# A change to a kernel

A Trainium2 kernel in raw Bass. Each change is traced through the code before it is run; then its result is given, and at the end why.

## The inputs

The reference program's inputs, by name, type and shape:

~~~text
x: float32 [16, 256, 512]
ctx_2048: float32 [16, 256, 512]
g_xattn: float32 [2]
g_ffn: float32 [2]
L0_xattn_ssm_kernel: float32 [32, 512]
L0_xattn_D: float32 [32]
L0_ffn_sim_matrix: float32 [512, 32]
L0_ffn_gates: float32 [32]
L0_ffn_w_q: float32 [32, 64, 512]
L0_ffn_w_k: float32 [32, 64, 512]
L0_ffn_w_v: float32 [32, 64, 512]
L0_ffn_o_weights: float32 [32, 64, 512]
L1_ffn_w_router: float32 [512, 8]
L1_ffn_w_fc: float32 [8, 512, 512]
L1_ffn_w_proj: float32 [8, 512, 512]
~~~

## The kernel

This version passes the check below. Parts that the changes do not touch are left out, as marked.

~~~python
import numpy as np
from contextlib import ExitStack
import concourse.bass as bass
from concourse import mybir
F32 = mybir.dt.float32
F32R = mybir.dt.float32r
I32 = mybir.dt.int32
U32 = mybir.dt.uint32
ALU = mybir.AluOpType
ACT = mybir.ActivationFunctionType
AX = mybir.AxisListType
P = 128
B, T, C = 16, 256, 512
TH = T // P
CB = C // P
# ... lines 16 to 24 left out
E1 = 8
UNITS = B * TH
TILES9 = 2 * UNITS + E1 - 1
ROW = C + 4
# ... lines 29 to 31 left out
def ap(view, offset, dims):
    return bass.AP(view.tensor, view.offset + offset, [list(view.ap[0])] + [list(d) for d in dims])
class Chain:
    def __init__(self, sem, eng):
        self.sem, self.eng, self.n = sem, eng, 0
    def inc(self, instruction):
        instruction.then_inc(self.sem, 1)
        self.n += 1
        return self.n
    def wait(self, count=None):
        self.eng.wait_ge(self.sem, self.n if count is None else count)
    def link(self, instruction):
        self.inc(instruction)
        self.wait()
# ... lines 46 to 79 left out
def pipelined(eng, count, lag, step, tail=0):
# ... lines 81 to 101 left out
def _build(nc, a, out, whole):
    def sem(name, ctx=whole):
        return ctx.enter_context(nc.semaphore(name))
    def sb(ctx, name, shape, dt=F32):
        return ctx.enter_context(nc.sbuf_tensor(name, shape, dt))[:]
    def pb(ctx, name, shape, dt=F32):
        return ctx.enter_context(nc.psum_tensor(name, shape, dt))[:]
# ... lines 109 to 116 left out
    ident = sb(whole, "ident", [P, P])
    gates = sb(whole, "gates", [P, 4])
# ... lines 119 to 123 left out
    XN = sb(whole, "XN", [P, UNITS, ROW])
    def x_rows(b):
        return [ap(XN, (TH * b + th) * ROW, [[1, C]]) for th in range(TH)]
    with ExitStack() as era1:
        QT = sb(era1, "QT", [P, H0 * HALF * CB * B8 * HD0])
        HSTEP, HALFSTEP, BLKSTEP = HALF * CB * B8 * HD0, CB * B8 * HD0, B8 * HD0
# ... lines 130 to 134 left out
        with ExitStack() as st:
# ... lines 136 to 145 left out
            s_x = [sem(f"s_x{i}", st) for i in range(2)]
            s_q, s_tr, s_ev, s_dve, s_mv, s_rs, s_std, s_kp, s_skip, s_kps, s_g = [sem(n, st) for n in (
                "s_q", "s_tr", "s_ev", "s_dve", "s_mv", "s_rs", "s_std", "s_kp", "s_skip", "s_kps", "s_g")]
            block = st.enter_context(nc.Block())
            @block.sync
            def _(sp):
                def load(b, u):
                    sp.dma_start(ap(XN, TH * b * ROW, [[ROW, TH], [1, C]]), a["x"][b].rearrange("(th p) c -> p th c", p=P)).then_inc(s_x[u], 16)
                load(0, 0)
                load(1, 1)
                sp.dma_start(kp, a["kern_pad"]).then_inc(s_kp, 16)
                sp.dma_start(skip, a["skip"].rearrange("(h o) -> h o", o=1)).then_inc(s_kp, 16)
                sp.dma_start(gates_raw, a["g"].partition_broadcast(P)).then_inc(s_g, 16)
                with sp.Fori(1, B // 2) as i:
                    for u in range(2):
                        sp.wait_ge(s_x[u], 16 * i)
                        load(2 * i + u, u)
                sp.wait_ge(s_skip, 1)
                sp.dma_start(KP, kp).then_inc(s_kps, 16)
                sp.wait_ge(s_kps, 16)
            @block.vector
            def _(dve):
# ... lines 168 to 171 left out
                def root(b, u, i):
                    dve.wait_ge(s_std, b + 1)
                    dve.wait_ge(s_q, b + 1)
                    return scale_steps(dve, chain, mv[u][:, :, 1], std[u], work[u], rstd[u], EPS, mv[u][:, :, 0], shift[u])
# ... lines 176 to 187 left out
            def _(pool):
                pool.memset(eps, EPS).then_inc(s_eps, 1)
                pool.memset(ident, 0.0).then_inc(s_ident, 1)
                pool.wait_ge(s_ident, 1)
                pool.affine_select(out=ident, in_=ident, compare_op=ALU.not_equal, fill=1.0, base=0,
                                   pattern=[[-1, P]], channel_multiplier=1).then_inc(s_ident, 1)
            @block.scalar
            def _(act):
# ... lines 196 to 198 left out
                def norm(b, u, i):
                    act.wait_ge(s_rs, b + 1)
                    act.wait_ge(s_tr, b + 1)
                    for th, row in enumerate(x_rows(b)):
                        n = act.activation(qt[u][:, th, :], row, ACT.Identity, scale=rstd[u][:, th:th + 1], bias=shift[u][:, th:th + 1])
                    n.then_inc(s_q, 1)
                def root(b, u, i):
                    act.wait_ge(s_mv, b + 1)
                    act.activation(std[u], mv[u][:, :, 1], ACT.Sqrt, bias=eps).then_inc(s_std, 1)
# ... lines 208 to 219 left out
            def _(pe):
                pe.wait_ge(s_ident, 2)
                pe.sem_inc(s_tr, 2)
                pe.sem_inc(s_q, 2)
                pe.sem_inc(s_ev, 2)
                with pe.Fori(0, B // 2) as i:
                    for u in range(2):
                        b = 2 * i + u
                        pe.wait_ge(s_q, b + 3)
                        pe.wait_ge(s_ev, b + 1)
                        for th in range(TH):
                            for k in range(CB):
                                t = pe.transpose(pq[u][:, k, th * P:(th + 1) * P], qt[u][:, th, k * P:(k + 1) * P], ident)
                        t.then_inc(s_tr, 1)
        with ExitStack() as st:
# ... lines 235 to 238 left out
            R = [sb(st, f"R{i}", [P, CB * B8, 4 * HD0]) for i in range(2)]
            X = [sb(st, f"X{i}", [P, CB * B8, HD0]) for i in range(2)]
# ... lines 241 to 245 left out
            s_y = sem("s_y", st)
# ... lines 247 to 252 left out
            block = st.enter_context(nc.Block())
            @block.sync
            def _(sp):
                with sp.Fori(0, H0 // 2) as i:
                    sp.wait_ge(s_kl, i + 1)
                    sp.dma_start(ct, a["ctx"].rearrange("b (th p) c -> b p th c", p=P)[i]).then_inc(s_c, 16)
                    for u in range(2):
                        h = 2 * i + u
                        sp.wait_ge(s_kv, 2 * h + 2)
                        sp.dma_start(kc[u].rearrange("p n c -> p (n c)"), a["ctx_conv"][h]).then_inc(s_kc[u], 16)
                        sp.wait_ge(s_y, 2 * h + 2)
                        sp.dma_start(toep[u], bass.AP(KP.tensor, h * (P - 1 + C), [[1, P], [1, C]])).then_inc(s_tp[u], 16)
            @block.gpsimd
            def _(pool):
# ... lines 267 to 285 left out
            def _(act):
# ... lines 287 to 303 left out
            def _(pe):
# ... lines 305 to 321 left out
            def _(dve):
# ... lines 323 to 326 left out
                def half_head(h, u, half):
# ... lines 328 to 333 left out
                    def columns(start, dims):
                        return ap(qc[u], q0 + start, [[2 * HD0, n]] + dims)
# ... lines 336 to 363 left out
        with ExitStack() as st:
# ... lines 365 to 412 left out
            px, ph, pS, small = pk[0:3], pk[3:6], pk[6], pk[7]
# ... lines 414 to 426 left out
            s_w = [sem(f"s_w3{i}", st) for i in range(4)]
            s_wv = [sem(f"s_wv3{i}", st) for i in range(HR // GR)]
            s_st = [sem(f"s_st3{i}", st) for i in range(3)]
            block = st.enter_context(nc.Block())
# ... lines 431 to 434 left out
            def turned(j):
                b, th = j // TH, j % TH
                base = (b // B8) * HALFSTEP + (b % B8) * HD0 + th * (H0 // TH) * HSTEP
# ... lines 438 to 440 left out
            def after(signal, eng, count):
                if count > 0:
                    eng.wait_ge(signal, count)
            @block.sync
            def _(sp):
# ... lines 446 to 490 left out
            def _(pool):
# ... lines 492 to 505 left out
                def first(q):
# ... lines 507 to 552 left out
            def _(pe):
                def back(j):
                    pe.wait_ge(s_ot, j + 1)
                    after(s_x1, pe, j - 2)
                    for k in range(CB):
                        m = pe.transpose(px[j % 3][:, k * P:(k + 1) * P], ot[j % 3][:, k, :], ident)
                    m.then_inc(s_t1, 1)
# ... lines 560 to 645 left out
            def _(dve):
# ... lines 647 to 697 left out
                chain.link(dve.scalar_tensor_tensor(t["logits"], p_aff, rn[:, E0:], rn[:, 0:E0], ALU.mult, ALU.mult))
                chain.link(dve.tensor_tensor(t["logits"], t["logits"], t["sig"], ALU.subtract))
# ... lines 700 to 738 left out
            def _(act):
# ... lines 740 to 743 left out
                def weights(n):
                    r = n % HR
                    act.wait_ge(s_act, 1 + n)
                    if n < HR:
                        act.wait_ge(s_wv[r // GR], 16 * HQ)
                        act.activation(junk, WV[:, r, :], ACT.Copy, accum_out=wsum[:, r:r + 1]).then_inc(s_act, 1)
                    else:
                        if n == HR:
                            act.activation(wneg, wsum, ACT.Copy, scale=-1.0 / C).then_inc(s_e0, 1)
                            act.wait_ge(s_e0, 2)
                        act.activation(WV[:, r, :], WV[:, r, :], ACT.Identity, bias=wneg[:, r:r + 1]).then_inc(s_act, 1)
                def roots(n, of, lo, hi):
# ... lines 756 to 758 left out
                    act.activation(guess[:, lo:hi], lnv[:, lo:hi], ACT.Exp, scale=-0.5).then_inc(s_gs, 1)
                act.wait_ge(s_in4, 32)
                act.activation(t["esig"], eg, ACT.Exp, scale=-1.0).then_inc(s_act, 1)
# ... lines 762 to 774 left out
                act.activation(rn, ln, ACT.Exp, scale=-0.5).then_inc(s_act, 1)
                act.wait_ge(s_sr, 3)
                act.activation(t["e"], t["z"], ACT.Exp, bias=zmax, accum_out=zsum).then_inc(s_act, 1)
                for r in range(HR):
# ... lines 779 to 782 left out
                    act.activation(WOS[:, n % 2, r % GR, :], p_o[r % 2], ACT.Copy).then_inc(s_wa, 1)
                def hidden(s):
                    act.wait_ge(s_pc, 2 * s + 2)
                    after(s_py, act, 2 * TH * (s - 1))
                    act.activation(cb[s % 2], pc[s % 2][:, 0:T], ACT.Copy).then_inc(s_cb, 1)
                def norm(n):
                    b = 2 * ORDER[n // 2] + n % 2
                    act.wait_ge(s_rs, STEPS * (LAST + 1 + n // 2 + 1))
                    after(s_ql, act, n - 1)
                    for th in range(TH):
                        at = 4 * (n // 2) + 2 * th + n % 2
                        e = act.activation(q[n % 2][:, th, :], row(TH * b + th), ACT.Identity,
                                           scale=rstd[:, at:at + 1], bias=shift[:, at:at + 1])
                    e.then_inc(s_q, 1)
                    act.wait_ge(s_q, n + 1)
                    after(s_st[n % 3], act, 32 * (n // 3))
                    act.activation(qh[n % 3].bitcast(F32R), q[n % 2], ACT.Copy).then_inc(s_qh, 1)
# ... lines 800 to 816 left out
    earlier = sb(whole, "earlier7", [P, P])
    every = sb(whole, "every7", [P, P])
    upto = sb(whole, "upto7", [P, E1, E1])
    power = sb(whole, "power7", [P, E1])
    run = [sb(whole, f"run7{i}", [P, E1]) for i in range(2)]
# ... lines 822 to 824 left out
    s_norm = sem("s_norm")
    s_xd = sem("s_xd")
    wr = sb(whole, "wr", [P, CB, 32])
# ... lines 828 to 837 left out
    WP = sb(whole, "WP", [P, E1, CB, C])
    WF = sb(whole, "WF", [P, E1, CB, C])
    slots = sb(whole, "slots", [P, TILES9], U32)
    share = sb(whole, "share", [P, TILES9])
    TEi = sb(whole, "TEi", [1, TILES9], I32)
    s_wf = sem("s_wf")
    s_wp = sem("s_wp9")
    s_xe = sem("s_xe")
    s_pad = sem("s_pad_7")
    s_x = [sem(f"s_x9{i}") for i in range(3)]
    xs = [ap(XN, i * C, [[1, C]]) for i in range(3)]
    def gather(pool, j):
        pool.indirect_dma_start(out=xs[j % 3], out_offset=None, in_=XD,
                                in_offset=bass.IndirectOffsetOnAxis(ap=slots[:, j:j + 1], axis=0)).then_inc(s_x[j % 3], 16)
    with ExitStack() as st:
# ... lines 853 to 855 left out
        pA = [pb(st, f"pA{i}", [P, 2, C]) for i in range(2)]
        pB = [pb(st, f"pB{i}", [P, C]) for i in range(2)]
        pO = [pb(st, f"pO{i}", [P, C]) for i in range(2)]
        s_ld = [sem(f"s_ld{i}", st) for i in range(4)]
        s_v = [sem(f"s_v{i}", st) for i in range(4)]
        s_st = [sem(f"s_st6{i}", st) for i in range(4)]
# ... lines 862 to 880 stand in the diff
        ranki = sb(st, "ranki7", [P, 2, G], I32)
        tile = sb(st, "tile7", [P, GROUPS * PICKS])
        numbers = sb(st, "numbers7", [P, UNITS + 1 + P])
        Ni = sb(st, "Ni7", [P, E1], I32)
        t8 = {n: sb(st, n + "_7t", [P, E1]) for n in ("nt", "incl", "base")}
        t88 = sb(st, "t88_7", [P, E1, E1])
        owner = sb(st, "owner7", [1, TILES9])
# ... lines 888 to 898 stand in the diff
        pLg = [pA[1][:, i] for i in range(2)]
        pM = by_expert(pB[0])
        pP = [by_expert(pB[1]), by_expert(pO[0])]
        pS = pO[1][:, 0:2 * TILES9].rearrange("p (v q) -> p v q", v=2)
        pN = pO[1][:, C - E1:]
        (s_t, s_ev, s_l, s_lg, s_m, s_gap, s_e2, s_took, s_pos, s_in, s_R, s_w, s_dve, s_cnt, s_Q, s_V, s_W, s_pl, s_wz,
# ... lines 905 to 910 stand in the diff
        block = st.enter_context(nc.Block())
        TRIP = 4
        NS = 3 * HD1
# ... lines 914 to 921 left out
        def unit_loop(eng, body):
# ... lines 923 to 936 left out
        def bank(u, n):
# ... lines 938 to 940 left out
        def wait(eng, signal, count):
            if not isinstance(count, int) or count > 0:
                eng.wait_ge(signal, count)
# ... lines 944 to 947 left out
        def _(sp):
# ... lines 949 to 954 left out
            def store(j, u):
                sp.wait_ge(s_x3, j + 1)
                sp.dma_start(X3[j], ap(XN, j * ROW, [[1, C]])).then_inc(s_st[u], 16)
            def store_normed(j):
                sp.wait_ge(s_norm, j + 1)
                late = isinstance(j, int) and j >= EARLY
                sp.dma_start(XDu[j], ap(XN, j * ROW, [[1, C]])).then_inc(s_xe if late else s_xd, 16)
            def shift(j, u):
                sp.wait_ge(s_exp, made(j - 1, TURN) if not isinstance(j, int) or j > 0 else 1)
                for row in range(2):
                    part = tops[row * NH:(row + 1) * NH]
                    sp.dma_start(qs[u][NS + row:NS + row + 1], bass.AP(part.tensor, part.offset, [list(part.ap[0]), [C, 1], [1, C]])).then_inc(s_md, 16)
# ... lines 967 to 987 left out
            sp.dma_start(wr[:, :, 0:E1], a["w_router"].rearrange("(k p) e -> p k e", p=P)).then_inc(s_wr, 16)
            unit_loop(sp, body)
            def load_fc(e):
                sp.dma_start(WF[:, e], a["w_fc"][e].rearrange("(k p) d -> p k d", p=P)).then_inc(s_wf, 16)
            def load_proj(e):
                sp.dma_start(WP[:, e], a["w_proj"][e].rearrange("(k p) c -> p k c", p=P)).then_inc(s_wp, 16)
            store(UNITS - 2, TRIP - 2)
            sp.wait_ge(s_b, made(UNITS - 1, TILES - 1))
            load_proj(4)
            store(UNITS - 1, TRIP - 1)
            for n, e in enumerate((5, 6, 7, 2, 3)):
                sp.wait_ge(s_t, 2 * n + 6)
                load_proj(e)
                if n >= 1:
                    store_normed(EARLY + n - 1)
            sp.wait_ge(s_av, CB * UNITS)
            sp.wait_ge(s_sum, 2 * UNITS)
            sp.wait_ge(s_md, 32 * UNITS)
# ... lines 1006 to 1012 stand in the diff
            sp.wait_ge(s_con, CONSTANTS)
            sp.dma_start(out["out"][B * T:], pad).then_inc(s_pad, 16)
            sp.dma_start(XD[B * T:], pad).then_inc(s_pad, 16)
            for u in range(TRIP):
                sp.wait_ge(s_st[u], 16 * UNITS // TRIP)
            sp.wait_ge(s_pad, 32)
        @block.gpsimd
        def _(pool):
            pool.memset(wr, 0.0).then_inc(s_wz, 1)
# ... lines 1022 to 1043 left out
            def refine(j, u):
                pool.wait_ge(s_root, 2 * j + 2)
                r = guess[u]
                pool.sem_inc(s_go, 1)
                pool.tensor_scalar(work[u], mv[u][:, 1:2], EPS, r, ALU.add, ALU.mult).then_inc(s_rs, 1)
                pool.wait_ge(s_rs, 4 * j + 1)
                pool.sem_inc(s_go, 1)
                pool.tensor_scalar(work[u], work[u], r, -0.5, ALU.mult, ALU.mult).then_inc(s_rs, 1)
                pool.wait_ge(s_rs, 4 * j + 2)
                pool.sem_inc(s_go, 1)
                pool.tensor_scalar(rstd[u], work[u], 1.5, r, ALU.add, ALU.mult).then_inc(s_rs, 1)
                pool.wait_ge(s_rs, 4 * j + 3)
                pool.sem_inc(s_go, 1)
                pool.tensor_scalar(shift[u], mv[u][:, 0:1], rstd[u], -1.0, ALU.mult, ALU.mult).then_inc(s_rs, 1)
                pool.wait_ge(s_rs, 4 * j + 4)
            def halves(j, u):
                pool.wait_ge(s_red, DUOS * j + DUOS)
                wait(pool, s_b, made(j - 2, TURN) if not isinstance(j, int) or j > 1 else j)
                pool.sem_inc(s_go, 1)
                pool.tensor_copy(split[:, :, 0:NH].bitcast(F32R), low[u % 2]).then_inc(s_sp, 1)
                pool.wait_ge(s_sp, 2 * j + 1)
                pool.tensor_tensor(split[:, :, NH:].bitcast(F32R), low[u % 2], split[:, :, 0:NH], ALU.subtract).then_inc(s_sp, 1)
                pool.wait_ge(s_sp, 2 * j + 2)
            def add_row(j):
                pool.wait_ge(s_att, j + 1)
# ... lines 1069 to 1071 left out
            def body(j, i, u):
# ... lines 1073 to 1076 left out
                for n in range(2):
                    pool.tensor_tensor(part_sum[:, 2 * n:2 * n + 2], pt[0][:, 2 * n:2 * n + 2], pt[1][:, 2 * n:2 * n + 2],
                                       ALU.add).then_inc(s_add, 1)
                    pool.wait_ge(s_add, 4 * j + n + 1)
                pool.wait_ge(s_exp, made(j, place(j, 2, NH - 1)))
                for n in range(2):
                    pool.tensor_tensor(part_sum[:, 2 * n:2 * n + 2], part_sum[:, 2 * n:2 * n + 2], pt[2][:, 2 * n:2 * n + 2],
                                       ALU.add).then_inc(s_add, 1)
                    pool.wait_ge(s_add, 4 * j + n + 3)
                if exists(j - 1):
                    add_row(j - 1)
                if exists(j - 3):
                    refine(j - 3, (u + 1) % TRIP)
# ... lines 1090 to 1092 left out
            add_row(UNITS - 1)
            for u in range(1, TRIP):
                refine(UNITS - TRIP + u, u)
            pool.wait_ge(s_slots, 1)
# ... lines 1097 to 1104 stand in the diff
                if not exists(j):
                    return
                n, half = t // 2, t % 2
                if t == 0:
# ... lines 1109 to 1112 left out
                m = pe.matmul(pA[n % 2][:, half, :], qs[u][0:NS, h, m0:m0 + P].bitcast(F32R), ks[u][0:NS, h, :].bitcast(F32R),
# ... lines 1114 to 1137 left out
            def sums(j, u, last):
                if last:
                    pe.wait_ge(s_exp, made(j, place(j, CB - 1, NH - 1)))
                else:
                    pe.wait_ge(s_add, 4 * j + 4)
                    wait(pe, s_att, j)
# ... lines 1144 to 1176 left out
            maxima(0, pB[1])
            pe.wait_ge(s_one, 5)
            for t in range(2 * LEAD):
                score(1, 0, 1, t)
            unit_loop(pe, body)
# ... lines 1182 to 1205 stand in the diff
                if g == 1:
                    pe.wait_ge(s_ln, UNITS)
                after(s_in, pe, g - 1)
                mine, to = taken[g % 2], pP[g % 2]
                pe.matmul(to.rearrange("p n e -> p (n e)"), earlier, mine.rearrange("p n e -> p (n e)"), start=True, stop=False)
                pe.matmul(to, every, ap(run[g % 2], 0, [[0, G], [1, E1]]), start=False, stop=False)
# ... lines 1212 to 1217 stand in the diff
            for n in range(CB):
# ... lines 1219 to 1250 stand in the diff
            def keep(j, rows, count):
                act.wait_ge(s_b, count)
                if not isinstance(j, int) or j > 0:
                    act.wait_ge(s_md, 32 * j)
                act.activation(tops.bitcast(F32R), rows[0:2 * NH, :], ACT.Copy).then_inc(s_exp, 1)
            def logarithm(j, u):
                act.wait_ge(s_sum, 2 * j + 2)
                wait(act, s_inv, j)
                act.activation(lns, pO[(u + 1) % 2], ACT.Ln).then_inc(s_ln, 1)
            def inverse(j):
                act.wait_ge(s_ln, j + 1)
                wait(act, s_att, j)
                act.activation(inv, lns, ACT.Exp, scale=-1.0).then_inc(s_inv, 1)
            def root(j, u, n):
                if n == 0:
                    act.wait_ge(s_mv, j + 1)
                    act.activation(lnv[u], mv[u][:, 1:2], ACT.Ln, bias=eps).then_inc(s_root, 1)
                else:
                    act.wait_ge(s_root, 2 * j + 1)
                    act.activation(guess[u], lnv[u], ACT.Exp, scale=-0.5).then_inc(s_root, 1)
            def norm(j, i, u):
                act.wait_ge(s_rs, 4 * j + 4)
                act.wait_ge(s_st[u], 16 * i + 16)
                row = ap(XN, j * ROW, [[1, C]])
                act.activation(row, row, ACT.Identity, scale=rstd[u], bias=shift[u]).then_inc(s_norm, 1)
            def body(j, i, u):
                for s in range(CB):
                    wait(act, s_av, CB * (j - 1) + s + 1)
                    if s < CB - 1:
                        wait(act, s_add, 4 * j - 2 if s < 2 else 4 * j)
                    else:
                        wait(act, s_sum, 2 * j)
                    for h in range(NH):
                        n = place(j, s, h)
                        act.wait_ge(s_b, made(j, n))
                        act.activation(pt[s][:, h, :], bank(u, n), ACT.Exp, scale=SCALE1).then_inc(s_exp, 1)
# ... lines 1287 to 1292 left out
                        if NH * s + h == TURN - 1 and exists(j + 1):
                            keep(j + 1, bank(u, TURN), made(j, TURN))
# ... lines 1295 to 1298 left out
            keep(0, pB[1], 1)
            unit_loop(act, body)
            def columns(n):
                act.wait_ge(s_t, n + 1)
                after(s_l, act, n // CB - 1)
                act.activation(xT[n % (2 * CB)], pT[n % 2], ACT.Copy).then_inc(s_ev, 1)
            def logits(g):
# ... lines 1306 to 1341 stand in the diff
                if not exists(j):
                    return
                if n == 0:
                    wait(dve, s_sp, 2 * j - 2)
                dve.wait_ge(s_a, DUOS * j + n + 1)
                t = 2 * n
                dve.tensor_reduce(ap(low[u % 2], t % CB * NH + t // CB, [[NH, 2], [1, 1]]), pA[n % 2], op=ALU.max, axis=AX.X, negate=True).then_inc(s_red, 1)
            def scale(j, u):
# ... lines 1350 to 1352 left out
                dve.scalar_tensor_tensor(att, pO[u % 2], gates[:, 1:2], inv, ALU.mult, ALU.mult).then_inc(s_att, 1)
            def measure(j, u):
                dve.wait_ge(s_x3, j + 1)
                dve.bn_stats(stats6[:, u % 2, :], ap(XN, j * ROW, [[1, C]])).then_inc(s_bn, 1)
                dve.wait_ge(s_bn, 2 * j + 1)
                dve.sem_inc(s_go, 1)
                dve.bn_aggr(mv[u], stats6[:, u % 2, :]).then_inc(s_bn, 1)
                dve.wait_ge(s_bn, 2 * j + 2)
                dve.sem_inc(s_mv, 1)
            def body(j, i, u):
                for beat in range(1, TILES, 2):
                    to = ahead(j, i, u, beat)
                    reduce(*to[:3], to[3] // 2)
                    if beat == 5 and exists(j - 2):
                        measure(j - 2, (u + 2) % TRIP)
                    if beat == 13 and exists(j - 1):
                        scale(j - 1, u - 1)
# ... lines 1370 to 1374 left out
            chain = Chain(s_dve, dve)
            link, inc = chain.link, chain.inc
            def spread(view):
                return ap(view, 0, [[1, G], [0, E1]])
# ... lines 1379 to 1385 stand in the diff
                link(dve.tensor_reduce(mark, eq, op=ALU.max, axis=AX.X))
# ... lines 1387 to 1393 stand in the diff
                link(dve.tensor_reduce(pm2, eq, op=ALU.max, axis=AX.X))
                link(dve.tensor_tensor(two, eq, spread(pm2), ALU.is_equal))
                after(s_pos, dve, g - 1)
                link(dve.tensor_tensor(taken[g % 2], one, two, ALU.add))
                dve.sem_inc(s_took, 1)
                link(dve.tensor_reduce(more, taken[g % 2].rearrange("p n e -> p e n"), op=ALU.add, axis=AX.X))
                after(s_pos, dve, g)
                link(dve.tensor_tensor(run[(g + 1) % 2], run[g % 2], more, ALU.add))
                if g == GROUPS - 1:
                    dve.sem_inc(s_cnt, 1)
            def settle(g):
                dve.wait_ge(s_pos, g + 1)
                link(dve.tensor_tensor(chosen, which[:, g], ap(pP[g % 2], 0, [[0, 2], [E1, G], [1, E1]]), ALU.mult))
                link(dve.tensor_reduce(rank[:, g], chosen, op=ALU.add, axis=AX.X))
                link(dve.tensor_copy(ranki, rank[:, g]))
                link(dve.tensor_scalar(ranki, ranki, 7, None, ALU.arith_shift_right))
# ... lines 1410 to 1426 stand in the diff
            measure(UNITS - 2, TRIP - 2)
            scale(UNITS - 1, TRIP - 1)
            for g in range(GROUPS):
# ... lines 1430 to 1561 stand in the diff
    import concourse.bacc as _bacc
    from concourse.bass_utils import run_bass_kernel_spmd as _run
    ctx = _np.asarray(ctx_2048)
    conv = ctx.reshape(HALF, B8, H0, HD0, CB, P)[..., ::-1].transpose(2, 5, 0, 4, 1, 3)
    conv = _np.concatenate([conv, conv[..., :CYC - HD0]], axis=-1)
# ... lines 1567 to 1590 left out
~~~

## The check

Each version is built for the chip and then run in the instruction-level simulator with its race detector on. The run must end, and the outputs must be finite and agree with the reference within bounds. A version can fail by a data race, a semaphore race, a deadlock, NaN or inf, wrong values, a read of memory that it has not written, or a refusal by the build. The simulator fills memory that was never written with NaN and refuses most reads of bytes that still belong to an earlier tile.

## Change 1, to the kernel above

~~~diff
--- before.py
+++ after.py
@@ -862,19 +862,21 @@
         (s_c, s_one, s_a, s_red, s_sp, s_b, s_exp, s_md, s_add, s_sum, s_av, s_ln, s_inv, s_att, s_x3, s_go, s_bn, s_mv) = [
             sem(n + "_6", st) for n in ("s_c", "s_one", "s_a", "s_red", "s_sp", "s_b", "s_exp", "s_md", "s_add", "s_sum",
                                         "s_av", "s_ln", "s_inv", "s_att", "s_x3", "s_go", "s_bn", "s_mv")]
-        G = 4
+        G = 8
         GROUPS = UNITS // G
+        QUAD = 4
+        QUADS = UNITS // QUAD
+        CHUNKS = 2 * GROUPS
         PICKS = 2 * G
         EARLY = UNITS - 4
-        xT = [ap(WP, n * C, [[1, G * P]]) for n in range(2 * CB)]
+        xT = [ap(WP, n * C, [[1, QUAD * P]]) for n in range(2 * CB)]
         lgT = [WF[:, 7, i] for i in range(2)]
         eq = sb(st, "eq7", [P, G, E1])
         lg2 = sb(st, "lg27", [P, G, E1])
         which = sb(st, "which7", [P, GROUPS, 2, G, E1])
         taken = [sb(st, f"taken7{i}", [P, G, E1]) for i in range(2)]
-        first, nextbest, mark, pm2, wgt = (sb(st, n + "7", [P, G]) for n in ("first", "next", "mark", "pm2", "wgt"))
-        e2 = [sb(st, f"e27{i}", [P, G]) for i in range(2)]
-        gap = [sb(st, f"gap7{i}", [P, G]) for i in range(2)]
+        first, nextbest, mark, pm2 = (sb(st, n + "7", [P, G]) for n in ("first", "next", "mark", "pm2"))
+        e2, gap, wgt = (sb(st, n + "7", [P, GROUPS, G]) for n in ("e2", "gap", "wgt"))
         more = sb(st, "more7", [P, E1])
         chosen = sb(st, "chosen7", [P, 2, G, E1])
         rank, high, inside, value, weight = (sb(st, n + "7", [P, GROUPS, 2, G]) for n in ("rank", "high", "inside", "value", "weight"))
@@ -888,11 +890,11 @@
         fold = sb(st, "fold7", [P, E1])
         idm, padid, count = numbers[:, 0:UNITS], numbers[:, UNITS:UNITS + 1], numbers[:, UNITS + 1:]
         ROOM = GROUPS * PICKS * P
-        R = [ap(XN, g * PICKS * P, [[P, PICKS], [1, P]]) for g in range(GROUPS)]
-        VW = [ap(XN, ROOM + g * PICKS * 2 * TILES9, [[2 * TILES9, PICKS], [TILES9, 2], [1, TILES9]]) for g in range(4)]
-        Q = [ap(XN, ROOM + (8 + g) * PICKS * TILES9, [[TILES9, PICKS], [1, TILES9]]) for g in range(4)]
-        chosen_all = ap(XN, ROOM + 12 * PICKS * TILES9, [[E1, GROUPS * PICKS], [1, E1]])
-        above = ap(XN, ROOM + 12 * PICKS * TILES9 + GROUPS * PICKS * E1, [[E1, TILES9], [1, E1]])[0:1]
+        R = [ap(XN, c * G * P, [[P, G], [1, P]]) for c in range(CHUNKS)]
+        VW = [ap(XN, ROOM + n * G * 2 * TILES9, [[2 * TILES9, G], [TILES9, 2], [1, TILES9]]) for n in range(4)]
+        Q = [ap(XN, ROOM + (8 + n) * G * TILES9, [[TILES9, G], [1, TILES9]]) for n in range(4)]
+        chosen_all = ap(XN, ROOM + 12 * G * TILES9, [[E1, GROUPS * PICKS], [1, E1]])
+        above = ap(XN, ROOM + 12 * G * TILES9 + GROUPS * PICKS * E1, [[E1, TILES9], [1, E1]])[0:1]
         def by_expert(bank):
             return bank[:, 0:G * E1].rearrange("p (n e) -> p n e", e=E1)
         pT = [pA[0][:, i] for i in range(2)]
@@ -905,6 +907,14 @@
          s_slots) = [
             sem(n + "_7", st) for n in ("s_t", "s_ev", "s_l", "s_lg", "s_m", "s_gap", "s_e2", "s_took", "s_pos",
                                         "s_in", "s_R", "s_w", "s_dve", "s_cnt", "s_Q", "s_V", "s_W", "s_pl", "s_wz", "s_slots")]
+        xc, hr, hT, ys = ([ap(XN, (3 + 2 * n + i) * C, [[1, C]]) for i in range(2)] for n in range(4))
+        xc, hT = ([t.rearrange("p (k n) -> p k n", n=P) for t in ring] for ring in (xc, hT))
+        pX, pH = ([bank[:, i] for i in range(2)] for bank in pA)
+        pX = [bank.rearrange("p (k n) -> p k n", n=P) for bank in pX]
+        pG = [bank.rearrange("p (k n) -> p k n", n=P) for bank in pB]
+        pY = pO
+        s_xt, s_xc, s_h, s_hr, s_g, s_hT, s_y, s_ys, s_add9 = [sem(n + "_9", st) for n in (
+            "s_xt", "s_xc", "s_h", "s_hr", "s_g", "s_hT", "s_y", "s_ys", "s_add")]
         def after(signal, eng, n):
             if n > 0:
                 eng.wait_ge(signal, n)
@@ -1006,7 +1016,7 @@
             for e in range(E1 - 1):
                 sp.wait_ge(s_t, 2 * e + 16)
                 load_fc(e)
-            sp.wait_ge(s_m, GROUPS)
+            sp.wait_ge(s_m, QUADS)
             load_fc(E1 - 1)
             load_proj(0)
             load_proj(1)
@@ -1097,8 +1107,17 @@
             pool.wait_ge(s_xd, 16 * EARLY)
             pool.wait_ge(s_xe, 16 * TRIP)
             pool.wait_ge(s_pad, 32)
-            gather(pool, 0)
-            gather(pool, 1)
+            for j in range(3):
+                gather(pool, j)
+            for j in range(TILES9):
+                if j + 3 < TILES9:
+                    after(s_xt, pool, j + 1)
+                    gather(pool, j + 3)
+                pool.wait_ge(s_ys, j + 1)
+                after(s_add9, pool, 16 * j)
+                pool.indirect_dma_start(out=out["out"], out_offset=bass.IndirectOffsetOnAxis(ap=slots[:, j:j + 1], axis=0),
+                                        in_=ys[j % 2], in_offset=None, compute_op=ALU.add).then_inc(s_add9, 16)
+            pool.wait_ge(s_add9, 16 * TILES9)
         @block.tensor
         def _(pe):
             def score(j, i, u, t):
@@ -1182,24 +1201,24 @@
             values(UNITS - 1, UNITS // TRIP - 1, TRIP - 1, 2)
             values(UNITS - 1, UNITS // TRIP - 1, TRIP - 1, 3)
             def turn(n):
-                g, k = n // CB, n % CB
+                q, k = n // CB, n % CB
                 if k == 0:
-                    pe.wait_ge(s_norm, G * g + G)
+                    pe.wait_ge(s_norm, QUAD * q + QUAD)
                 after(s_ev, pe, n - 1)
-                for u in range(G):
-                    t = pe.transpose(pT[n % 2][:, u * P:(u + 1) * P], ap(XN, (G * g + u) * ROW + k * P, [[1, P]]), ident)
+                for u in range(QUAD):
+                    t = pe.transpose(pT[n % 2][:, u * P:(u + 1) * P], ap(XN, (QUAD * q + u) * ROW + k * P, [[1, P]]), ident)
                 t.then_inc(s_t, 1)
-            def route(g):
-                pe.wait_ge(s_ev, CB * g + CB)
-                after(s_lg, pe, g - 1)
+            def route(q):
+                pe.wait_ge(s_ev, CB * q + CB)
+                after(s_lg, pe, q - 1)
                 for k in range(CB):
-                    m = pe.matmul(pLg[g % 2][32 * k:32 * k + 32], wr[:, k, :], xT[(CB * g + k) % (2 * CB)], start=True, stop=True)
+                    m = pe.matmul(pLg[q % 2][32 * k:32 * k + 32], wr[:, k, :], xT[(CB * q + k) % (2 * CB)], start=True, stop=True)
                 m.then_inc(s_l, 1)
-            def flip(g):
-                pe.wait_ge(s_lg, g + 1)
-                after(s_gap, pe, g)
-                for u in range(G):
-                    t = pe.matmul(pM[:, u, :], lgT[g % 2][:, u * P:(u + 1) * P], fold, start=True, stop=True)
+            def flip(q):
+                pe.wait_ge(s_lg, q + 1)
+                after(s_gap, pe, q // 2)
+                for u in range(QUAD):
+                    t = pe.matmul(pM[:, q % 2 * QUAD + u, :], lgT[q % 2][:, u * P:(u + 1) * P], fold, start=True, stop=True)
                 t.then_inc(s_m, 1)
             def standing(g):
                 pe.wait_ge(s_took, g + 1)
@@ -1212,6 +1231,10 @@
                 for n in range(G - 1):
                     m = pe.matmul(to[:, n + 1:], every, ap(mine, n * E1, [[0, G - 1 - n], [1, E1]]), start=False, stop=(n == G - 2))
                 m.then_inc(s_pos, 1)
+            def totals():
+                pe.wait_ge(s_cnt, 1)
+                pe.wait_ge(s_att, UNITS)
+                pe.matmul(pN, every, run[GROUPS % 2], start=True, stop=True).then_inc(s_cnt, 1)
             pe.wait_ge(s_red, DUOS * UNITS)
             pe.wait_ge(s_wr, 16)
             pe.wait_ge(s_con, CONSTANTS)
@@ -1219,32 +1242,70 @@
                 turn(n)
             sums(UNITS - 1, TRIP - 1, False)
             sums(UNITS - 1, TRIP - 1, True)
-            for g in range(GROUPS):
-                if g + 1 < GROUPS:
+            for q in range(QUADS):
+                if q + 1 < QUADS:
                     for n in range(CB):
-                        turn(CB * (g + 1) + n)
-                if g == 1:
+                        turn(CB * (q + 1) + n)
+                if q == 1:
                     pe.wait_ge(s_exp, made(UNITS - 1, TILES - 1))
                     pe.wait_ge(s_dve, 1)
-                if g > 0:
-                    flip(g - 1)
-                route(g)
-                if g > 1:
-                    standing(g - 2)
-            standing(GROUPS - 2)
-            flip(GROUPS - 1)
+                if q > 0:
+                    flip(q - 1)
+                route(q)
+                if q > 1 and q % 2:
+                    standing((q - 3) // 2)
+            flip(QUADS - 1)
+            totals()
             standing(GROUPS - 1)
-            pe.wait_ge(s_cnt, 1)
-            pe.wait_ge(s_att, UNITS)
-            pe.matmul(pN, every, run[GROUPS % 2], start=True, stop=True).then_inc(s_cnt, 1)
-            for g in range(GROUPS):
-                pe.wait_ge(s_R, g + 1)
-                pe.wait_ge(s_V, g + 1)
-                pe.wait_ge(s_W, g + 1)
-                for c in range(PICKS):
-                    m = pe.matmul(pS.rearrange("p v q -> p (v q)"), R[g][:, c, :], VW[g % 4][:, c].rearrange("p v q -> p (v q)"),
-                                  start=(g == 0 and c == 0), stop=(g == GROUPS - 1 and c == PICKS - 1))
+            for c in range(CHUNKS):
+                pe.wait_ge(s_R, c + 1)
+                pe.wait_ge(s_V, c + 1)
+                pe.wait_ge(s_W, c + 1)
+                for n in range(G):
+                    m = pe.matmul(pS.rearrange("p v q -> p (v q)"), R[c][:, n, :], VW[c % 4][:, n].rearrange("p v q -> p (v q)"),
+                                  start=(c == 0 and n == 0), stop=(c == CHUNKS - 1 and n == G - 1))
                 m.then_inc(s_pl, 1)
+            def across(j):
+                pe.wait_ge(s_x[j % 3], 16 * (j // 3) + 16)
+                after(s_xc, pe, j - 1)
+                for k in range(CB):
+                    t = pe.transpose(pX[j % 2][:, k, :], xs[j % 3][:, k * P:(k + 1) * P], ident)
+                t.then_inc(s_xt, 1)
+            def up(j):
+                e = pe.value_load(TEi[0:1, j:j + 1], min_val=0, max_val=(E1 - 1) * CB * C)
+                pe.wait_ge(s_xc, j + 1)
+                after(s_hr, pe, j - 1)
+                for k in range(CB):
+                    m = pe.matmul(pH[j % 2], xc[j % 2][:, k, :], ap(WF, e + k * C, [[1, C]]), start=(k == 0), stop=(k == CB - 1))
+                m.then_inc(s_h, 1)
+            def back(j):
+                pe.wait_ge(s_hr, j + 1)
+                after(s_hT, pe, j - 1)
+                for k in range(CB):
+                    t = pe.transpose(pG[j % 2][:, k, :], hr[j % 2][:, k * P:(k + 1) * P], ident)
+                t.then_inc(s_g, 1)
+            def down(j):
+                e = pe.value_load(TEi[0:1, j:j + 1], min_val=0, max_val=(E1 - 1) * CB * C)
+                pe.wait_ge(s_hT, j + 1)
+                after(s_ys, pe, j - 1)
+                for k in range(CB):
+                    m = pe.matmul(pY[j % 2], hT[j % 2][:, k, :], ap(WP, e + k * C, [[1, C]]), start=(k == 0), stop=(k == CB - 1))
+                m.then_inc(s_y, 1)
+            across(0)
+            pe.wait_ge(s_wf, 16 * E1)
+            up(0)
+            across(1)
+            back(0)
+            pe.wait_ge(s_wp, 16 * E1)
+            pe.wait_ge(s_slots, 2)
+            for j in range(TILES9):
+                if j + 1 < TILES9:
+                    up(j + 1)
+                if j + 2 < TILES9:
+                    across(j + 2)
+                down(j)
+                if j + 1 < TILES9:
+                    back(j + 1)
         @block.scalar
         def _(act):
             act.preload_act_table_set("natural_log_exp_and_others")
@@ -1306,36 +1367,37 @@
                 act.wait_ge(s_l, g + 1)
                 after(s_m, act, g - 1)
                 act.activation(lgT[g % 2], pLg[g % 2], ACT.Copy).then_inc(s_lg, 1)
-            def chances(g):
-                act.wait_ge(s_gap, g + 1)
-                after(s_w, act, g - 1)
-                act.activation(e2[g % 2], gap[g % 2], ACT.Exp).then_inc(s_e2, 1)
             for n in range(CB):
                 columns(n)
             logarithm(UNITS - 1, TRIP - 1)
             inverse(UNITS - 1)
-            for g in range(GROUPS):
-                if g + 1 < GROUPS:
+            for q in range(QUADS):
+                if q + 1 < QUADS:
                     for n in range(CB):
-                        columns(CB * (g + 1) + n)
-                logits(g)
-                if g < TRIP:
-                    norm(EARLY + g, UNITS // TRIP - 1, g)
-                if g + 1 < TRIP:
+                        columns(CB * (q + 1) + n)
+                logits(q)
+                if q < TRIP:
+                    norm(EARLY + q, UNITS // TRIP - 1, q)
+                if q + 1 < TRIP:
                     for n in range(2):
-                        root(EARLY + g + 1, g + 1, n)
-                if g > 1:
-                    chances(g - 2)
-            chances(GROUPS - 2)
-            chances(GROUPS - 1)
-            for g in range(GROUPS):
-                act.wait_ge(s_Q, g + 1)
-                act.wait_ge(s_w, GROUPS)
-                after(s_pl, act, g - 3)
-                for c in range(PICKS):
-                    m = act.activation(VW[g % 4][:, c, 1, :], Q[g % 4][:, c, :], ACT.Copy,
-                                       scale=ap(weight, g * PICKS + c, [[1, 1]]))
+                        root(EARLY + q + 1, q + 1, n)
+            act.wait_ge(s_gap, GROUPS)
+            act.activation(e2, gap, ACT.Exp).then_inc(s_e2, 1)
+            act.wait_ge(s_w, 1)
+            for c in range(CHUNKS):
+                act.wait_ge(s_Q, c + 1)
+                after(s_pl, act, c - 3)
+                for n in range(G):
+                    m = act.activation(VW[c % 4][:, n, 1, :], Q[c % 4][:, n, :], ACT.Copy,
+                                       scale=ap(weight, c * G + n, [[1, 1]]))
                 m.then_inc(s_W, 1)
+            for j in range(TILES9):
+                act.wait_ge(s_h, j + 1)
+                after(s_g, act, j - 1)
+                act.activation(hr[j % 2], pH[j % 2], ACT.Relu).then_inc(s_hr, 1)
+                act.wait_ge(s_g, j + 1)
+                after(s_y, act, j - 1)
+                act.activation(hT[j % 2], pG[j % 2], ACT.Square).then_inc(s_hT, 1)
         @block.vector
         def _(dve):
             def reduce(j, i, u, n):
@@ -1379,7 +1441,7 @@
             levels = ap(power, 0, [[0, G], [1, E1]])
             def pick(g):
                 one, two, lg = which[:, g, 0], which[:, g, 1], pM
-                dve.wait_ge(s_m, g + 1)
+                dve.wait_ge(s_m, 2 * g + 2)
                 link(dve.tensor_reduce(first, lg, op=ALU.max, axis=AX.X))
                 link(dve.tensor_tensor(eq, lg, spread(first), ALU.is_equal))
                 link(dve.tensor_tensor(eq, eq, levels, ALU.mult))
@@ -1387,7 +1449,7 @@
                 link(dve.tensor_tensor(one, eq, spread(mark), ALU.is_equal))
                 link(dve.scalar_tensor_tensor(lg2, one, -FMAX, lg, ALU.mult, ALU.add))
                 link(dve.tensor_reduce(nextbest, lg2, op=ALU.max, axis=AX.X))
-                inc(dve.tensor_tensor(gap[g % 2], nextbest, first, ALU.subtract))
+                inc(dve.tensor_tensor(gap[:, g], nextbest, first, ALU.subtract))
                 link(dve.tensor_tensor(eq, lg2, spread(nextbest), ALU.is_equal))
                 dve.sem_inc(s_gap, 1)
                 link(dve.tensor_tensor(eq, eq, levels, ALU.mult))
@@ -1410,17 +1472,34 @@
                 link(dve.tensor_copy(high[:, g], ranki))
                 link(dve.scalar_tensor_tensor(inside[:, g], high[:, g], -float(P), rank[:, g], ALU.mult, ALU.add))
                 dve.sem_inc(s_in, 1)
-                if g == 0:
+            def places(c):
+                if c == 0:
                     dve.wait_ge(s_xd, 16 * EARLY)
-                dve.tensor_tensor(R[g], ap(count, 0, [[0, PICKS], [1, P]]),
-                                  ap(inside, g * PICKS, [[1, PICKS], [0, P]]), ALU.is_equal).then_inc(s_R, 1)
-                inc(dve.tensor_tensor(value[:, g], ap(idm, G * g, [[0, 2], [1, G]]), inside[:, g], ALU.subtract))
-                dve.wait_ge(s_e2, g + 1)
-                link(dve.tensor_scalar(wgt, e2[g % 2], 1.0, None, ALU.add))
+                dve.tensor_tensor(R[c], ap(count, 0, [[0, G], [1, P]]),
+                                  ap(inside, c * G, [[1, G], [0, P]]), ALU.is_equal).then_inc(s_R, 1)
+            def tables():
+                dve.wait_ge(s_cnt, 2)
+                link(dve.tensor_scalar(Ni, pN, float(P - 1), None, ALU.add))
+                link(dve.tensor_scalar(Ni, Ni, 7, None, ALU.arith_shift_right))
+                link(dve.tensor_copy(t8["nt"], Ni))
+                link(dve.tensor_tensor(t88, upto, ap(t8["nt"], 0, [[0, E1], [1, E1]]), ALU.mult))
+                link(dve.tensor_reduce(t8["incl"], t88, op=ALU.add, axis=AX.X))
+                link(dve.tensor_tensor(t8["base"], t8["incl"], t8["nt"], ALU.subtract))
+            def weights():
+                dve.wait_ge(s_e2, 1)
+                link(dve.tensor_scalar(wgt, e2, 1.0, None, ALU.add))
                 link(dve.reciprocal(wgt, wgt))
-                link(dve.tensor_scalar(weight[:, g, 0], wgt, gates[:, 3:4], None, ALU.mult))
-                link(dve.tensor_tensor(weight[:, g, 1], weight[:, g, 0], e2[g % 2], ALU.mult))
+                link(dve.tensor_scalar(weight[:, :, 0], wgt, gates[:, 3:4], None, ALU.mult))
+                link(dve.tensor_tensor(weight[:, :, 1], weight[:, :, 0], e2, ALU.mult))
                 dve.sem_inc(s_w, 1)
+            def where(c):
+                after(s_pl, dve, c - 3)
+                dve.tensor_tensor(Q[c % 4], ap(count, 0, [[0, G], [1, TILES9]]),
+                                  ap(tile, c * G, [[1, G], [0, TILES9]]), ALU.is_equal).then_inc(s_Q, 1)
+            def what(c):
+                dve.wait_ge(s_Q, c + 1)
+                dve.tensor_tensor(VW[c % 4][:, :, 0, :], Q[c % 4], ap(value, c * G, [[1, G], [0, TILES9]]),
+                                  ALU.mult).then_inc(s_V, 1)
             link(dve.tensor_reduce(fold, ap(ident, 0, [[1, E1], [32, CB]]), op=ALU.add, axis=AX.X))
             dve.wait_ge(s_con, CONSTANTS)
             link(dve.tensor_copy(numbers, numi))
@@ -1430,132 +1509,48 @@
                 pick(g)
                 if g == 0:
                     measure(UNITS - 1, TRIP - 1)
-                else:
-                    settle(g - 1)
+                if g < GROUPS - 2:
+                    settle(g)
+                    places(2 * g)
+                    places(2 * g + 1)
+            settle(GROUPS - 2)
+            tables()
             settle(GROUPS - 1)
-            dve.wait_ge(s_cnt, 2)
-            link(dve.tensor_scalar(Ni, pN, float(P - 1), None, ALU.add))
-            link(dve.tensor_scalar(Ni, Ni, 7, None, ALU.arith_shift_right))
-            link(dve.tensor_copy(t8["nt"], Ni))
-            link(dve.tensor_tensor(t88, upto, ap(t8["nt"], 0, [[0, E1], [1, E1]]), ALU.mult))
-            link(dve.tensor_reduce(t8["incl"], t88, op=ALU.add, axis=AX.X))
-            link(dve.tensor_tensor(t8["base"], t8["incl"], t8["nt"], ALU.subtract))
             dve.wait_ge(s_xe, 16 * TRIP)
             link(dve.tensor_tensor(chosen_all, which.rearrange("p g w n e -> p (g w n) e"),
                                    ap(t8["base"], 0, [[0, GROUPS * PICKS], [1, E1]]), ALU.mult))
             link(dve.tensor_reduce(tile, chosen_all, op=ALU.add, axis=AX.X))
             link(dve.tensor_tensor(tile, tile, high.rearrange("p g w n -> p (g w n)"), ALU.add))
-            def where(g):
-                after(s_pl, dve, g - 3)
-                dve.tensor_tensor(Q[g % 4], ap(count, 0, [[0, PICKS], [1, TILES9]]),
-                                  ap(tile, g * PICKS, [[1, PICKS], [0, TILES9]]), ALU.is_equal).then_inc(s_Q, 1)
-            def what(g):
-                dve.wait_ge(s_Q, g + 1)
-                dve.tensor_tensor(VW[g % 4][:, :, 0, :], Q[g % 4], ap(value, g * PICKS, [[1, PICKS], [0, TILES9]]),
-                                  ALU.mult).then_inc(s_V, 1)
             where(0)
-            for g in range(GROUPS):
-                if g + 1 < GROUPS:
-                    where(g + 1)
-                what(g)
+            weights()
+            link(dve.tensor_tensor(value, ap(idm, 0, [[G, GROUPS], [0, 2], [1, G]]), inside, ALU.subtract))
+            for c in range(CHUNKS):
+                if c + 1 < CHUNKS:
+                    where(c + 1)
+                what(c)
+                if c < CHUNKS // 2:
+                    places(CHUNKS // 2 + c)
             link(dve.tensor_tensor(above, ap(count[0:1], 0, [[1, TILES9], [0, E1]]),
                                    ap(t8["incl"][0:1], 0, [[0, TILES9], [1, E1]]), ALU.is_ge))
             link(dve.tensor_reduce(owner, above, op=ALU.add, axis=AX.X))
             inc(dve.tensor_scalar(TEi, owner, float(E1 - 1), float(CB * C), ALU.min, ALU.mult))
-            dve.wait_ge(s_pl, GROUPS)
+            dve.wait_ge(s_pl, CHUNKS)
             link(dve.tensor_scalar(slots, pS[:, 0, :], padid, None, ALU.add))
             dve.sem_inc(s_slots, 1)
             link(dve.tensor_copy(share, pS[:, 1, :]))
-    with ExitStack() as st:
-        xT, hr, hT, ys = ([ap(XN, (3 + 2 * n + i) * C, [[1, C]]) for i in range(2)] for n in range(4))
-        xT, hT = ([t.rearrange("p (k n) -> p k n", n=P) for t in ring] for ring in (xT, hT))
-        pT = [pb(st, f"p9T{i}", [P, CB, P]) for i in range(2)]
-        pH = [pb(st, f"pH{i}", [P, C]) for i in range(2)]
-        pG = [pb(st, f"pG{i}", [P, CB, P]) for i in range(2)]
-        pY = [pb(st, f"pY{i}", [P, C]) for i in range(2)]
-        s_t, s_xT, s_h, s_hr, s_g, s_hT, s_y, s_ys, s_add = [sem(n + "_9", st) for n in (
-            "s_t", "s_xT", "s_h", "s_hr", "s_g", "s_hT", "s_y", "s_ys", "s_add")]
-        block = st.enter_context(nc.Block())
-        def after(signal, eng, n):
-            if n > 0:
-                eng.wait_ge(signal, n)
-        @block.tensor
-        def _(pe):
+            dve.sem_inc(s_slots, 1)
             def columns(j):
-                pe.wait_ge(s_x[j % 3], 16 * (j // 3) + 16)
-                after(s_xT, pe, j - 1)
-                for k in range(CB):
-                    t = pe.transpose(pT[j % 2][:, k, :], xs[j % 3][:, k * P:(k + 1) * P], ident)
-                t.then_inc(s_t, 1)
-            def up(j):
-                e = pe.value_load(TEi[0:1, j:j + 1], min_val=0, max_val=(E1 - 1) * CB * C)
-                pe.wait_ge(s_xT, j + 1)
-                after(s_hr, pe, j - 1)
-                for k in range(CB):
-                    m = pe.matmul(pH[j % 2], xT[j % 2][:, k, :], ap(WF, e + k * C, [[1, C]]), start=(k == 0), stop=(k == CB - 1))
-                m.then_inc(s_h, 1)
-            def turn(j):
-                pe.wait_ge(s_hr, j + 1)
-                after(s_hT, pe, j - 1)
-                for k in range(CB):
-                    t = pe.transpose(pG[j % 2][:, k, :], hr[j % 2][:, k * P:(k + 1) * P], ident)
-                t.then_inc(s_g, 1)
-            def down(j):
-                e = pe.value_load(TEi[0:1, j:j + 1], min_val=0, max_val=(E1 - 1) * CB * C)
-                pe.wait_ge(s_hT, j + 1)
-                after(s_ys, pe, j - 1)
-                for k in range(CB):
-                    m = pe.matmul(pY[j % 2], hT[j % 2][:, k, :], ap(WP, e + k * C, [[1, C]]), start=(k == 0), stop=(k == CB - 1))
-                m.then_inc(s_y, 1)
-            columns(0)
-            pe.wait_ge(s_wf, 16 * E1)
-            up(0)
-            columns(1)
-            turn(0)
-            pe.wait_ge(s_wp, 16 * E1)
-            for j in range(TILES9):
-                if j + 1 < TILES9:
-                    up(j + 1)
-                if j + 2 < TILES9:
-                    columns(j + 2)
-                down(j)
-                if j + 1 < TILES9:
-                    turn(j + 1)
-        @block.scalar
-        def _(act):
-            for j in range(TILES9):
-                act.wait_ge(s_h, j + 1)
-                after(s_g, act, j - 1)
-                act.activation(hr[j % 2], pH[j % 2], ACT.Relu).then_inc(s_hr, 1)
-                act.wait_ge(s_g, j + 1)
-                after(s_y, act, j - 1)
-                act.activation(hT[j % 2], pG[j % 2], ACT.Square).then_inc(s_hT, 1)
-        @block.vector
-        def _(dve):
-            def columns(j):
-                dve.wait_ge(s_t, j + 1)
+                dve.wait_ge(s_xt, j + 1)
                 after(s_h, dve, j - 1)
-                dve.tensor_copy(xT[j % 2], pT[j % 2]).then_inc(s_xT, 1)
+                dve.tensor_copy(xc[j % 2], pX[j % 2]).then_inc(s_xc, 1)
             columns(0)
             columns(1)
             for j in range(TILES9):
                 if j + 2 < TILES9:
                     columns(j + 2)
                 dve.wait_ge(s_y, j + 1)
-                after(s_add, dve, 16 * (j - 1))
+                after(s_add9, dve, 16 * (j - 1))
                 dve.tensor_scalar(ys[j % 2], pY[j % 2], share[:, j:j + 1], None, ALU.mult).then_inc(s_ys, 1)
-        @block.gpsimd
-        def _(pool):
-            gather(pool, 2)
-            for j in range(TILES9):
-                if j + 3 < TILES9:
-                    after(s_t, pool, j + 1)
-                    gather(pool, j + 3)
-                pool.wait_ge(s_ys, j + 1)
-                after(s_add, pool, 16 * j)
-                pool.indirect_dma_start(out=out["out"], out_offset=bass.IndirectOffsetOnAxis(ap=slots[:, j:j + 1], axis=0),
-                                        in_=ys[j % 2], in_offset=None, compute_op=ALU.add).then_inc(s_add, 16)
-            pool.wait_ge(s_add, 16 * TILES9)
 def kernel(x, ctx_2048, g_xattn, g_ffn, L0_xattn_ssm_kernel, L0_xattn_D, L0_ffn_sim_matrix, L0_ffn_gates,
            L0_ffn_w_q, L0_ffn_w_k, L0_ffn_w_v, L0_ffn_o_weights, L1_ffn_w_router, L1_ffn_w_fc, L1_ffn_w_proj):
     import numpy as _np
~~~

### Trace

1. Hunks in order.
 - Setup: G becomes 8, so GROUPS=4, PICKS=16; QUADS=8, CHUNKS=8 (UNITS=32, TILES9=71). `xT` keeps width 512. `e2`, `gap`, `wgt` hold all groups. `R`, `VW`, `Q`, `chosen_all`, `above` are recut in XN.
 - New expert views: `xc`, `hr`, `hT`, `ys` in XN; `pX`, `pH` in pA, `pG`=pB, `pY`=pO; nine `_9` semaphores.
 - SP: `s_m` target becomes QUADS.
 - Pool: three gathers, then the scatter loop, now in this block.
 - PE: quads, `totals`, chunks, and the expert loop.
 - ACT: quads, one `Exp` for all groups, chunks, expert loop.
 - DVE: `pick` waits `2g+2`; `places`, `tables`, `weights`, `where`, `what`; expert loop.
 - The last block, its PSUM tensors and its barrier go away.

2. Space. R: 8×8×128=8192 floats, and ROOM=4×16×128=8192. VW n starts at 8192+1136n and ends at 12736. Q starts at 8192+8×568=12736 and ends at 15008. `chosen_all` ends at 15520, `above` at 16088, below XN's 32×516=16512. Expert views end at 11×512=5632. The fixed buffers `eq`, `lg2`, `taken`, `chosen` and smaller ones grow by about 1.3 KiB; the total cannot be formed because many allocations are left out. PSUM: pA takes 4 banks, pB 2, pO 2: eight, and the removed ones took the same banks later.

3. Can quads and picks deadlock? PE q=2: turns 12..15, flip(1) with `after(s_gap, pe, 0)`, so no wait. `s_m` is 2, so pick(0) runs and does `sem_inc(s_gap)`, then measure(31). ACT q=2 does columns 12..15, logits(2), norm(30), root(31), which needs that measure; its input flip(1) needs logits(1) from ACT q=1 and, through turns 14 and 15 ahead of it, columns 12 and 13, which ACT does before root(31). At q=3 PE does flip(2) (`s_gap`≥1), route(3), standing(0). DVE settle(0) needs `s_pos` 1, just given. Middle: q=5 flip(4) needs `s_gap` 2, from pick(1), which needs `s_m` 4 from flip(3) at q=4; standing(1) follows. Last: q=7 flip(6) needs `s_gap` 3, from pick(2), whose `s_m` 6 came at q=6; standing(2) needs `s_took` 3. Then flip(7), pick(3) with `s_pos` 3, `s_cnt` 1, totals, standing(3) with `s_in` 2 from settle(1). The turns of q=7, issued at q=6, need `s_norm` 32, and norm(31) falls at ACT q=3. The cycle does not form.

4. Is pM overwritten while DVE reads it? flip(q) writes `pM[:, q % 2 * QUAD + u, :]`. flip(2) and flip(3) wait for `s_gap` 1, signalled after `first`, `eq` and `lg2` were linked, the only PSUM reads. Each `start=True` clears bits, not data, so flip(1) does not damage the half that flip(0) wrote. The `s_gap` wait keeps the bank to one engine.

5. `taken`, `run` and pP. pick(g) writes taken[g%2] after `s_pos` g-1 and run[(g+1)%2] after `s_pos` g. `totals` reads run[0] after pick(3) linked it. standing(3) writes pO[0] while `tables` reads pN in pO[1]: different banks. pS matmuls write pO[1] but wait for `s_V` 1, which DVE issues after tables. No bank collision there.

6. XN overlays at `places`. R[0], R[1] cover floats 0..2047, rows 0..3. `dve.wait_ge(s_xd, 16 * EARLY)` finishes the stores of rows 0..27, and standing(0) comes after the turns of quads up to 4; MATMULs complete in program order by the Trainium skill's TensorE page. R[2], R[3] reach row 7, after standing(1). R[4..7] are written after `s_pos` 4. VW and Q touch rows 15..31 after `s_xe` 64 and all turns. `s_R` counts 1..4 from g=0,1 and 5..8 from the chunk loop, in order.

7. Chunk contents. R, Q, VW, weight and value are all indexed c·G+n in the flat [GROUPS,2,G] order. `value` uses `[[G, GROUPS], [0, 2], [1, G]]`, three free dims, as the `chosen` product has. Its id is 8g+n, matching pM's (q%2)·4+u. At c=3, where(4) waits `s_pl` 1, and chunk 0 needs R, V, W counts 1 only: V by what(0), W by ACT after `s_w` 1, issued before the loop. `e2` waits `s_gap` 4; the unlinked gap write is covered by the following link. Last: what(7), `s_pl` 8. These counts agree.

8. Weights against the scratch in WP and WF. xT takes 8×512=4096 floats, experts 0 and 1 of WP; lgT is in WF expert 7. All are loaded after `s_m` 8, flip(7), which comes after route(7) on PE. The `s_t` targets up to 28 stay below 32.

9. The lost barrier: gathers. Pool waits `s_slots` 1, which follows `s_pl` 8, so R is fully read before xs (0..1535) is overwritten, gather(2) included. XD rows and pad are covered by `s_xd`, `s_xe` and `s_pad` 32. Later, gather(j+3) waits `s_xt` j+1; the last trip gathers 70 after across(67). Each s_x has one DMA in flight.

10. Does the scatter into `out` race the X3 stores or the pad? Pool has no `s_st` wait. But norm(28..31) waits `s_st[u]` 128 for each u before its `s_norm`; SP stores to XD after that, and Pool waits for the full `s_xe`. All X3 stores are therefore complete. The pad store is covered by `s_pad` 32. Scatter j waits `s_add9` 16j, so accumulates are serial.

11. TEi. `up(0)` does `value_load` before its `s_xc` wait, and TEi is written with `inc` alone. The following `link` on slots waits for the whole chain count, TEi included, before `s_slots`; then gather(0), `s_x[0]`, across(0)'s wait, and only then up(0). Ordered.

12. PSUM reuse by the experts. across(0) writes pA[0]; its ACT readers finished by `s_ev` 32. up writes pA[1], read by logits, finished by `s_lg` 8. back writes pB, read by pick(3) and settle(2), both before `s_V`. down(1) writes pO[1] while `share` might still be copied from pS; `pe.wait_ge(s_slots, 2)` comes after that linked copy.

13. Expert loop start: DVE columns(0), PE up(0), across(1), ACT hr(0), back(0), DVE columns(1). Trip 0: up(1), across(2), down(0), back(1). The last trip has down(70) alone. ys reuse waits `s_add9` 16(j-1). Rebound names such as `s_g`, `s_y`, `columns` are not read by printed code of this block before their new definitions, and `s_add9` leaves `s_add` intact.

14. Weighing: no fault found. The riskiest new access is the scatter-add to `out` without the barrier, closed by `act.wait_ge(s_st[u], 16 * i + 16)` through `s_xe`; next is PE into pO[1], closed by `s_slots` 2. Remaining doubt is the SBUF total and the lines left out. The forecast is a pass.

Verdict before the run: it passes the check (chance of passing: 83 in 100).

### Result

The version passed the check. It also gave the right result on a Trainium2 chip.

## Why change 1 passed

A near version failed with a data race:

~~~text
PsumBankConflict: PSUM bank conflict (core 0): PE WRITE(pB0) and the earlier DVE READ(pB0) both use PSUM bank 4, partitions 0-31, and nothing orders them: the earlier instruction is DVE instruction #1341 and engine PE is only synchronized with DVE instructions through #1335.
[cut]
~~~

From that version to this one:

~~~diff
--- before.py
+++ after.py
@@ -1442,5 +1442,5 @@
             def pick(g):
                 one, two, lg = which[:, g, 0], which[:, g, 1], pM
-                dve.wait_ge(s_m, g + 1)
+                dve.wait_ge(s_m, 2 * g + 2)
                 link(dve.tensor_reduce(first, lg, op=ALU.max, axis=AX.X))
                 link(dve.tensor_tensor(eq, lg, spread(first), ALU.is_equal))
~~~

`pM` is one PSUM bank filled in two halves: `flip(q)` writes `pM[:, q % 2 * QUAD + u, :]`, and `pick(g)` reads all eight units. Before its write, `flip(q)` waits for DVE only in `after(s_gap, pe, q // 2)`. That target is 0 for `flip(1)`, so nothing holds `flip(1)` behind `pick(0)`. In general, `flip(2 * g + 1)` has the same target as `flip(2 * g)`, namely `g`, and so does not wait for `pick(g)`.

`dve.wait_ge(s_m, 2 * g + 2)` closes this: DVE starts reading after both flips of the group. The next pair waits for `s_gap` `g + 1`, signalled after the reads of `pM` were linked.

The near version waited for `g + 1`, so `pick(0)` could start at `s_m` 1, after `flip(0)` alone. The message gives a PE write of `pB0` (`pM = by_expert(pB[0])`) against DVE read #1341, with PE synchronized only through #1335. The likely pair is `flip(1)` and a read in `pick(0)`; the message names no loop index. Before the change one flip filled the bank for each `pick`, and `flip(g)` waited for `s_gap` `g`, which made `g + 1` right there.

The rule, from the message and the Trainium skill's PSUM page, is that two engines must not use one bank and quadrant at once.

The trace in hindsight. The forecast was right. Step 3 holds the deciding fact, that `pick(0)` runs once `s_m` is 2, but uses it only against deadlock. Step 4 is false where it says "The `s_gap` wait keeps the bank to one engine": for `flip(1)` that target is 0, and the order comes from `s_m` `2 * g + 2`. Step 2 is false in "about 1.3 KiB": the printed buffers it speaks of grow by 292 floats, 1168 bytes or 1.14 KiB. Step 6 is off where it says that VW and Q touch rows 15..31: by step 2 they end at float 15008, in row 29, `chosen_all` ends in row 30, and only `above` reaches row 31; its waits cover those too. Step 14 ranked the scatter-add as riskiest and left this bank out. Step 2's open SBUF total rested on left-out allocations; the successful build settles it.

To carry over. When one reader's batch is now filled by two writes into the same PSUM bank, check that the reader's wait counts both writes, and that the writer's back-wait need not cover the second write because of it.
